# Splitting the expert scatter-add accumulator into even and odd halves, with new zeroing, load-back and residual steps

A Trainium2 kernel in raw Bass, reviewed for correctness before it was run.

## The reference

~~~python
import numpy as np
import jax
import jax.numpy as jnp
def _softmax(x, axis=-1):
    return jax.nn.softmax(x, axis=axis)
def _gelu(x):
    return jax.nn.gelu(x, approximate=True)
def _silu(x):
    return jax.nn.silu(x)
def _sigmoid(x):
    return jax.nn.sigmoid(x)
def _layernorm(x, axis=-1, eps=1e-05):
    m = jnp.mean(x, axis=axis, keepdims=True)
    v = jnp.var(x, axis=axis, keepdims=True)
    return (x - m) / jnp.sqrt(v + eps)
def _scatter_add(tgt, idx, src, axis=0):
    return tgt.at[idx].add(src)
def _segment_sum(src, seg, n):
    return jax.ops.segment_sum(src, seg, n)
kernel_name = 'mk_macaron_d1_jaxref_r8_874bb7'
def setup_inputs(seed: int=0):
    np.random.seed(seed)
    _w = jnp.asarray
    def _L0_attn_setup():
        import jax, jax.numpy as jnp
        import numpy as np
        B, T, C, NF = (8, 256, 128, 64)
        EPS = 1e-06
        def mmnorm(x):
            return x / (jnp.max(jnp.abs(x), axis=-1, keepdims=True) + EPS)
        def _scanner(y, x, freq_W, freq_b, out_W, out_b):
            z = jnp.concatenate([y, x], axis=-1)
            f = z @ freq_W + freq_b
            z = jnp.concatenate([jnp.sin(f), jnp.cos(f)], -1) @ out_W + out_b
            return mmnorm(z)
        key = jax.random.key(seed)
        ks = jax.random.split(key, 8)
        def w(k, shape, fan_in):
            return jax.random.normal(k, shape, jnp.float32) * (1.0 / np.sqrt(fan_in))
        return {'x': jax.random.normal(ks[0], (B, T, C), jnp.float32), 'attn_W': w(ks[1], (C, 2 * C), C), 'attn_b': jnp.zeros((2 * C,), jnp.float32), 'freq_W': w(ks[2], (2 * C, NF), 2 * C), 'freq_b': jnp.zeros((NF,), jnp.float32), 'out_W': w(ks[3], (2 * NF, C), 2 * NF), 'out_b': jnp.zeros((C,), jnp.float32), 'proj_W': w(ks[4], (C, C), C), 'proj_b': jnp.zeros((C,), jnp.float32), 'identity': jax.random.uniform(ks[5], (C,), jnp.float32)}
    _L0_attn_in = _L0_attn_setup()
    def _L0_ffn_setup():
        import jax, jax.numpy as jnp
        import numpy as np
        B, S, H, FF, E = (4, 512, 128, 512, 8)
        EPS = 1e-05
        key = jax.random.key(seed)
        ks = jax.random.split(key, 8)
        std = 0.02
        return {'x': jax.random.normal(ks[0], (B, S, H), jnp.float32), 'norm_weight': jnp.ones((H,), jnp.float32), 'router_w': jax.random.normal(ks[1], (E, H), jnp.float32) * std, 'router_b': jnp.zeros((E,), jnp.float32), 'fc1_w': jax.random.normal(ks[2], (E, FF, H), jnp.float32) * std, 'fc1_b': jnp.zeros((E, FF), jnp.float32), 'fc2_w': jax.random.normal(ks[3], (E, H, FF), jnp.float32) * std, 'fc2_b': jnp.zeros((E, H), jnp.float32)}
    _L0_ffn_in = _L0_ffn_setup()
    _d = {'L0_attn_x': _L0_attn_in['x'], 'L0_attn_attn_W': _L0_attn_in['attn_W'], 'L0_attn_attn_b': _L0_attn_in['attn_b'], 'L0_attn_freq_W': _L0_attn_in['freq_W'], 'L0_attn_freq_b': _L0_attn_in['freq_b'], 'L0_attn_out_W': _L0_attn_in['out_W'], 'L0_attn_out_b': _L0_attn_in['out_b'], 'L0_attn_proj_W': _L0_attn_in['proj_W'], 'L0_attn_proj_b': _L0_attn_in['proj_b'], 'L0_attn_identity': _L0_attn_in['identity'], 'L0_ffn_norm_weight': _L0_ffn_in['norm_weight'], 'L0_ffn_router_w': _L0_ffn_in['router_w'], 'L0_ffn_router_b': _L0_ffn_in['router_b'], 'L0_ffn_fc1_w': _L0_ffn_in['fc1_w'], 'L0_ffn_fc1_b': _L0_ffn_in['fc1_b'], 'L0_ffn_fc2_w': _L0_ffn_in['fc2_w'], 'L0_ffn_fc2_b': _L0_ffn_in['fc2_b']}
    _x0 = _d['L0_attn_x']
    _d['L0_attn_x'] = jax.random.normal(jax.random.fold_in(jax.random.key(seed), 1), (4, 512, 128), dtype=_x0.dtype)
    del _x0
    return _d
def reference(L0_attn_x, L0_attn_attn_W, L0_attn_attn_b, L0_attn_freq_W, L0_attn_freq_b, L0_attn_out_W, L0_attn_out_b, L0_attn_proj_W, L0_attn_proj_b, L0_attn_identity, L0_ffn_norm_weight, L0_ffn_router_w, L0_ffn_router_b, L0_ffn_fc1_w, L0_ffn_fc1_b, L0_ffn_fc2_w, L0_ffn_fc2_b):
    def _L0_attn_ref(x, attn_W, attn_b, freq_W, freq_b, out_W, out_b, proj_W, proj_b, identity):
        import jax, jax.numpy as jnp
        import numpy as np
        B, T, C, NF = (8, 256, 128, 64)
        EPS = 1e-06
        def mmnorm(x):
            return x / (jnp.max(jnp.abs(x), axis=-1, keepdims=True) + EPS)
        def _scanner(y, x, freq_W, freq_b, out_W, out_b):
            z = jnp.concatenate([y, x], axis=-1)
            f = z @ freq_W + freq_b
            z = jnp.concatenate([jnp.sin(f), jnp.cos(f)], -1) @ out_W + out_b
            return mmnorm(z)
        b, t, c = x.shape
        qv = x @ attn_W + attn_b
        q, v = (qv[..., :c], qv[..., c:])
        n = 1
        while n < t:
            prev = jnp.concatenate([jnp.broadcast_to(identity, (b, n, c)), q[:, :t - n]], axis=1)
            q = _scanner(prev, q, freq_W, freq_b, out_W, out_b)
            n *= 2
        Y = q * v
        return Y @ proj_W + proj_b
    def _L0_ffn_ref(x, norm_weight, router_w, router_b, fc1_w, fc1_b, fc2_w, fc2_b):
        import jax, jax.numpy as jnp
        import numpy as np
        B, S, H, FF, E = (4, 512, 128, 512, 8)
        EPS = 1e-05
        b, s, h = x.shape
        T = b * s
        e = router_w.shape[0]
        cap = T // e
        x_flat = x.reshape(T, h)
        xn = x_flat * jax.lax.rsqrt(jnp.mean(x_flat * x_flat, axis=-1, keepdims=True) + EPS) * norm_weight
        logits = xn @ router_w.T + router_b
        probs = jax.nn.softmax(logits, axis=-1)
        gates, idx = jax.lax.top_k(probs.T, cap)
        xe = xn[idx]
        hmid = jnp.einsum('ech,efh->ecf', xe, fc1_w) + fc1_b[:, None, :]
        hmid = jax.nn.gelu(hmid, approximate=False)
        ye = jnp.einsum('ecf,ehf->ech', hmid, fc2_w) + fc2_b[:, None, :]
        flat_idx = idx.reshape(-1)
        weighted = (ye * gates[..., None]).reshape(-1, h)
        out = jnp.zeros((T, h), x.dtype).at[flat_idx].add(weighted)
        gate_sums = jnp.zeros((T, 1), x.dtype).at[flat_idx].add(gates.reshape(-1, 1))
        out = out / jnp.maximum(gate_sums, 1e-09)
        return out.reshape(b, s, h)
    x = L0_attn_x
    x = x + 0.5 * _L0_ffn_ref(_layernorm(x, axis=-1), L0_ffn_norm_weight, L0_ffn_router_w, L0_ffn_router_b, L0_ffn_fc1_w, L0_ffn_fc1_b, L0_ffn_fc2_w, L0_ffn_fc2_b)
    x = x + _L0_attn_ref(_layernorm(x, axis=-1), L0_attn_attn_W, L0_attn_attn_b, L0_attn_freq_W, L0_attn_freq_b, L0_attn_out_W, L0_attn_out_b, L0_attn_proj_W, L0_attn_proj_b, L0_attn_identity)
    x = x + 0.5 * _L0_ffn_ref(_layernorm(x, axis=-1), L0_ffn_norm_weight, L0_ffn_router_w, L0_ffn_router_b, L0_ffn_fc1_w, L0_ffn_fc1_b, L0_ffn_fc2_w, L0_ffn_fc2_b)
    return x
_drawn_inputs = setup_inputs
def setup_inputs(seed=0):
    import zlib
    import numpy as np
    out = dict(_drawn_inputs(seed))
    spreads = {'L0_attn_attn_b': (0.0, 0.1),
     'L0_attn_freq_b': (0.0, 0.1),
     'L0_attn_out_b': (0.0, 0.1),
     'L0_attn_proj_b': (0.0, 0.1),
     'L0_ffn_norm_weight': (1.0, 0.2),
     'L0_ffn_router_b': (0.0, 0.763),
     'L0_ffn_fc1_b': (0.0, 0.441),
     'L0_ffn_fc2_b': (0.0, 0.1)}
    factors = {}
    for name, (base, spread) in spreads.items():
        noise = np.random.default_rng([zlib.crc32(name.encode()), seed]).standard_normal(out[name].shape)
        drawn = base * np.exp(spread * noise) if base else spread * noise
        out[name] = jnp.asarray(drawn.astype(out[name].dtype))
    for name, factor in factors.items():
        out[name] = (out[name] * factor).astype(out[name].dtype)
    return out
~~~

## The kernel before

This version passed the check below.

Parts that the change does not touch are left out, as marked.

~~~python
from contextlib import ExitStack
import numpy as np
import concourse.bass as bass
from concourse import mybir
BATCHES, SEQ, C = 4, 512, 128
P = 128
TOKENS = BATCHES * SEQ
TILES = TOKENS // P
TPB = SEQ // P
EXPERTS, FF = 8, 512
CAP = TOKENS // EXPERTS
FT = FF // P
CT = CAP // P
NF = 64
STEPS = (SEQ - 1).bit_length()
PAD = SEQ // 2
ROW = C + EXPERTS
BLOB = FF + FT * C + FT
LN_EPS, RMS_EPS, MM_EPS, GATE_EPS = 1e-5, 1e-5, 1e-6, 1e-9
PER_TURN = float(1.0 / (2.0 * np.pi))
ROUND = 1.5 * 2.0**23
TWO_PI = 6.283185
SHIFTS = [26, 22, 18, 14, 10, 6, 2]
DIGITS = len(SHIFTS)
LOW = 3
SIGN_TILES = 8
SIGN_SCALE = 2.0**60
SEGS = P // EXPERTS
ALU = mybir.AluOpType
ACT = mybir.ActivationFunctionType
# ... lines 31 to 34 left out
X = mybir.AxisListType.X
CF = {}
for _name, _width in (("ident", P), ("below", P), ("same", P), ("tile_of", TILES), ("slot", CAP), ("part", CT),
                      ("half", CT), ("parity", 2), ("third", 3), ("quarter", 1), ("base", 2)):
    CF[_name] = (sum(w for _, w in CF.values()), _width)
CF_WIDTH = sum(w for _, w in CF.values())
def constant_tables():
    f = np.zeros((P, CF_WIDTH), np.float32)
    at = {k: slice(o, o + w) for k, (o, w) in CF.items()}
    p = np.arange(P)
    e, g = p // SEGS, p % SEGS
    f[:, at["ident"]] = np.eye(P)
    f[:, at["below"]] = (e[:, None] == e[None]) & (g[:, None] < g[None])
    f[:, at["same"]] = e[:, None] == e[None]
    f[:, at["tile_of"]] = g[:, None] == np.arange(TILES)[None]
    f[:, at["slot"]] = np.arange(CAP)[None]
    f[:, at["part"]] = p[:, None] + P * np.arange(CT)[None]
    f[:, at["half"]] = f[:, at["part"]] + 0.5
    f[:, at["parity"]] = (e % 2)[:, None] == np.arange(2)[None]
    f[:, at["third"]] = p[:, None] == np.arange(3)[None]
    f[:, at["quarter"]] = (p >= NF)[:, None] * 0.25
    f[:, at["base"]] = (g * P)[:, None] * f[:, at["parity"]]
    i = np.zeros((P, 2 * DIGITS + 1 + LOW), np.int32)
    for d, s in enumerate(SHIFTS):
        i[:, d] = g << s
        i[:, DIGITS + d] = s
    i[:, 2 * DIGITS + 1:] = np.arange(1, LOW + 1)[None]
    return f, i
class Chain:
    def __init__(self, eng, sem):
# ... lines 65 to 67 left out
        self.n += 1
    def wait(self):
        self.eng.wait_ge(self.sem, self.base + self.n)
    def link(self, ins):
        self.mark(ins)
        self.wait()
def build(nc, x, attn_w, attn_b, freq_w, freq_b, out_w, out_b, proj_w, proj_b, identity,
          norm_w, router_wt, router_b, blob, fc2_b, const_f, const_i, out):
    ctx = ExitStack()
    with ctx:
        def sb(name, shape, dt=F32):
            return ctx.enter_context(nc.sbuf_tensor(name, shape, dt))
        def sem(name):
            return ctx.enter_context(nc.semaphore(name))
        rows_dram = [nc.dram_tensor(f"rows{k}", [TOKENS, ROW], F32, kind="Internal").ap() for k in range(2)]
        acc_dram = [nc.dram_tensor(f"acc{k}", [TOKENS, C], F32, kind="Internal").ap() for k in range(2)]
        cf = sb("cf", [P, CF_WIDTH])
        ci = sb("ci", [P, 2 * DIGITS + 1 + LOW], I32)
        def at_const(name):
            return CF[name][0], CF[name][0] + CF[name][1]
        def const(name):
            return cf[:, slice(*at_const(name))]
        ident = const("ident")
        xres = sb("xres", [P, TILES, C])
        normed = sb("normed", [P, TILES, ROW])
        stats = sb("stats", [P, TILES, 6])
        mv = sb("mv", [P, TILES, 2])
        newton = sb("newton", [P, 3, TILES])
        newton_b = sb("newton_b", [P, TILES])
        shift_by = sb("shift_by", [P, TILES])
        norm_col = sb("norm_col", [P, 1])
# ... lines 99 to 122 left out
        enough = sb("enough", [P, 1], BF16)
        compared = sb("compared", [P, TOKENS - SIGN_TILES * P], BF16)
        prob_t = sb("prob_t", [P, P])
        above = sb("above", [P, P])
# ... lines 127 to 138 left out
        same_bf = sb("same_bf", [P, P], BF16)
        before = sb("before", [P, EXPERTS * CT, P], BF16)
        token_in = sb("token_in", [P, EXPERTS * CT])
        token_f = sb("token_f", [P, EXPERTS * CT])
        token_i = sb("token_i", [P, EXPERTS * CT], I32)
        gate_sum = sb("gate_sum", [P, TILES])
        gate_cap = sb("gate_cap", [P, TILES])
        gate_rec = sb("gate_rec", [P, TILES])
        weights = sb("weights", [P, EXPERTS, BLOB])
        fc2_bias = sb("fc2_bias", [P, EXPERTS, C])
        taken = sb("taken", [P, EXPERTS, CT, ROW])
        taken_t = sb("taken_t", [P, 2, CAP])
        hidden = sb("hidden", [P, 2, FT, CAP])
        y_sum = sb("y_sum", [P, 2, CT, C])
        y_gated = sb("y_gated", [P, 4, CT, C])
        acc_sb = sb("acc_sb", [P, TILES, C])
        zeros = sb("zeros", [P, TPB * C])
        attn_w_sb = sb("attn_w_sb", [P, 2 * C])
        attn_b_sb = sb("attn_b_sb", [P, 2])
        freq_in = sb("freq_in", [P, 2, NF])
        freq_sb = sb("freq_sb", [P, 2, 2, NF])
        out_w_sb = sb("out_w_sb", [P, C])
        proj_w_sb = sb("proj_w_sb", [P, C])
        ident_col = sb("ident_col", [P, 1])
        freq_col = sb("freq_col", [P, 1])
        rows3 = sb("rows3", [3, 2, C])
        rest3 = sb("rest3", [3, 2, 2 * C])
        parts3 = sb("parts3", [3, 3, 2 * C], BF16)
        pick3 = sb("pick3", [3, 3, 2 * C])
        bias3 = sb("bias3", [3, 2, C], BF16)
        ones3 = sb("ones3", [3, P], BF16)
        phase = sb("phase", [P, 2, SEQ])
# ... lines 171 to 179 left out
        quad = ctx.enter_context(nc.psum_tensor("quad", [P, 4, SEQ], F32))
        bank = [ctx.enter_context(nc.psum_tensor(f"bank{i}", [P, SEQ], F32)) for i in range(4)]
        s_const = sem("s_const")
        s_x = [sem(f"s_x{b}") for b in range(BATCHES)]
        s_wts = sem("s_wts")
        s_zeros = sem("s_zeros")
        s_fc2_bias = sem("s_fc2_bias")
        s_expert = [sem(f"s_expert{e}") for e in range(EXPERTS)]
        s_pool = sem("s_pool")
        s_setup = sem("s_setup")
        s_attn_setup = sem("s_attn_setup")
        s_out = sem("s_out")
        s_dve = sem("s_dve")
        s_act = sem("s_act")
        ffn = []
        for k in range(2):
            f = {}
            for n in ("normed", "normed_act", "shift", "norm_ps", "norm_t", "logit", "centred", "exp", "prob",
                      "prob_et", "prob_ps", "prob_t", "wide", "odd", "cand_ps", "cand_neg", "needed", "low", "low_ps", "enough", "digit_ps", "cnt", "cnt_ps",
                      "pcnt", "pcnt_ps", "owner", "rank_ps", "token_act", "token", "gates", "gsum_ps", "rows",
                      "take_ps", "take_t", "hid_ps", "hid", "y_ps", "y", "acc", "res",
                      *(f"taken{e}" for e in range(EXPERTS)),
                      *(f"back{b}" for b in range(BATCHES))):
                f[n] = sem(f"s{k}_{n}")
            ffn.append(f)
        a_shift = sem("a_shift")
        a_normed = sem("a_normed")
        a_normed_act = sem("a_normed_act")
        a_norm_ps = sem("a_norm_ps")
        a_norm_t = sem("a_norm_t")
        a_qv_ps = sem("a_qv_ps")
        a_qv = sem("a_qv")
        a_f = sem("a_f")
        a_phase = sem("a_phase")
        a_turns = sem("a_turns")
        a_frac = sem("a_frac")
        a_waves = sem("a_waves")
        a_z = sem("a_z")
        a_qtok = sem("a_qtok")
        a_qt = sem("a_qt")
        a_q = sem("a_q")
        a_gated = sem("a_gated")
        a_proj = sem("a_proj")
        a_res = sem("a_res")
        own_tiles = TILES - SIGN_TILES
        block = ctx.enter_context(nc.Block())
        x_tiles = x.rearrange("b (t p) c -> p (b t) c", p=P)
        out_tiles = out.rearrange("b (t p) c -> p (b t) c", p=P)
        blob_e = blob.rearrange("(e p) n -> e p n", p=P)
        @block.sync
        def _(sp):
            for b in range(BATCHES):
                tiles = slice(b * TPB, (b + 1) * TPB)
                sp.dma_start(xres[:, tiles, :], x_tiles[:, tiles, :]).then_inc(s_x[b], 16)
            sp.dma_start(cf[:, :], const_f).then_inc(s_const, 16)
            sp.dma_start(ci[:, :], const_i).then_inc(s_const, 16)
            sp.dma_start(norm_col[:, :], norm_w.rearrange("(p a) -> p a", a=1)).then_inc(s_const, 16)
            sp.dma_start(router_sb[:, :], router_wt).then_inc(s_const, 16)
            sp.dma_start(router_bias[:, :], router_b.rearrange("(a e) -> a e", a=1).to_broadcast([P, EXPERTS]))\
              .then_inc(s_const, 16)
            sp.dma_start(attn_w_sb[:, :], attn_w).then_inc(s_wts, 16)
            sp.dma_start(attn_b_sb[:, :], attn_b).then_inc(s_wts, 16)
            sp.dma_start(freq_in[:, :, :], freq_w.rearrange("(h p) n -> p h n", p=P)).then_inc(s_wts, 16)
            sp.dma_start(out_w_sb[:, :], out_w).then_inc(s_wts, 16)
            sp.dma_start(proj_w_sb[:, :], proj_w).then_inc(s_wts, 16)
            sp.dma_start(ident_col[:, :], identity.rearrange("(p a) -> p a", a=1)).then_inc(s_wts, 16)
            for half in range(2):
                sp.dma_start(freq_col[half * NF:(half + 1) * NF, :], freq_b.rearrange("(p a) -> p a", a=1))\
                  .then_inc(s_wts, 16)
            for n, b in enumerate((out_b, proj_b)):
                sp.dma_start(rows3[:, n, :], b.rearrange("(a n) -> a n", a=1).to_broadcast([3, C])).then_inc(s_wts, 16)
            for k in range(2):
                f = ffn[k]
                sp.wait_ge(f["prob"], 1)
                sp.dma_start(rows_dram[k].rearrange("(t p) n -> p t n", p=P), normed[:, :, :]).then_inc(f["rows"], 16)
                if k == 0:
                    sp.dma_start(fc2_bias[:, :, :].rearrange("p e c -> p (e c)"),
                                 fc2_b.rearrange("(a e) c -> a (e c)", a=1).to_broadcast([P, EXPERTS * C]))\
                      .then_inc(s_fc2_bias, 16)
                    for e in range(EXPERTS):
                        sp.dma_start(weights[:, e, :], blob_e[e, :, :]).then_inc(s_expert[e], 16)
                sp.wait_ge(f["acc"], 16 * BATCHES + 32 * EXPERTS)
                for b in range(BATCHES):
                    tiles = slice(b * TPB, (b + 1) * TPB)
                    sp.dma_start(acc_sb[:, tiles, :], acc_dram[k].rearrange("(t p) c -> p t c", p=P)[:, tiles, :])\
                      .then_inc(f[f"back{b}"], 16)
            for b in range(BATCHES):
                tiles = slice(b * TPB, (b + 1) * TPB)
                sp.wait_ge(ffn[1]["res"], b + 1)
                sp.dma_start(out_tiles[:, tiles, :], xres[:, tiles, :]).then_inc(s_out, 16)
            sp.wait_ge(s_out, 16 * BATCHES)
        def attention_setup(chain):
            g = nc.gpsimd
            chain.eng.wait_ge(s_const, 16 * 5)
            chain.eng.wait_ge(s_wts, 16 * 10)
            g.tensor_copy(q[:, :, 0:PAD], ident_col[:, :].rearrange("p (a b) -> p a b", a=1)
                          .to_broadcast([P, BATCHES, PAD])).then_inc(s_attn_setup, 1)
            for d in range(2):
                g.tensor_scalar(freq_sb[:, :, d, :], freq_in[:, :, :], PER_TURN, None, ALU.mult)\
                    .then_inc(s_attn_setup, 1)
            chain.link(g.tensor_scalar(freq_col[:, :], freq_col[:, :], PER_TURN, None, ALU.mult))
            g.tensor_tensor(freq_col[:, :], freq_col[:, :], const("quarter"), ALU.add).then_inc(s_attn_setup, 1)
            rest = rows3[:, :, :].rearrange("p a c -> p (a c)")
            for n in range(3):
                chain.link(g.tensor_copy(parts3[:, n, :], rest))
                if n < 2:
                    chain.link(g.tensor_tensor(rest3[:, n, :], rest, parts3[:, n, :], ALU.subtract))
                    rest = rest3[:, n, :]
            third = cf[0:3, slice(*at_const("third"))]
            for n in range(3):
                chain.link(g.tensor_scalar(pick3[:, n, :], parts3[:, n, :], third[:, n:n + 1], None, ALU.mult))
            chain.link(g.tensor_tensor(pick3[:, 0, :], pick3[:, 0, :], pick3[:, 1, :], ALU.add))
            g.tensor_tensor(bias3[:, :, :].rearrange("p a c -> p (a c)"), pick3[:, 0, :], pick3[:, 2, :], ALU.add)\
                .then_inc(s_attn_setup, 1)
        @block.gpsimd
        def _(pool):
            chain = Chain(pool, s_pool)
            nc.gpsimd.memset(zeros[:, :], 0.0).then_inc(s_zeros, 1)
            nc.gpsimd.memset(ones3[:, :], 1.0).then_inc(s_setup, 1)
            pool.wait_ge(s_zeros, 1)
            for k in range(2):
                for b in range(BATCHES):
                    pool.dma_start(acc_dram[k].rearrange("(p t) c -> p (t c)", p=P)[:, b * TPB * C:(b + 1) * TPB * C],
                                   zeros[:, :]).then_inc(ffn[k]["acc"], 16)
            attention_setup(chain)
            def gather(f, k, e):
                pool.wait_ge(f["token"], e // 2 + 1)
                for c in range(CT):
                    n = e * CT + c
                    nc.gpsimd.indirect_dma_start(
                        out=taken[:, e, c, :], out_offset=None, in_=rows_dram[k],
                        in_offset=bass.IndirectOffsetOnAxis(ap=token_i[:, n:n + 1], axis=0))\
                      .then_inc(f[f"taken{e}"], 16)
            def scatter(f, k, e):
                pool.wait_ge(f["acc"], 16 * BATCHES + 32 * e)
                pool.wait_ge(f["y"], e + 1)
                for c in range(CT):
                    n = e * CT + c
                    nc.gpsimd.indirect_dma_start(
                        out=acc_dram[k], out_offset=bass.IndirectOffsetOnAxis(ap=token_i[:, n:n + 1], axis=0),
                        in_=y_gated[:, e % 4, c, :], in_offset=None, compute_op=ALU.add).then_inc(f["acc"], 16)
            for k in range(2):
                f = ffn[k]
                pool.wait_ge(f["rows"], 16)
                ahead = 6
                for e in range(ahead):
                    gather(f, k, e)
                for e in range(EXPERTS):
                    scatter(f, k, e)
                    if e + ahead < EXPERTS:
                        gather(f, k, e + ahead)
        @block.scalar
        def _(act):
            chain = Chain(act, s_act)
            def normalise_odd(b, ready):
                for g in range(b * TPB + 1, (b + 1) * TPB, 2):
                    ins = nc.scalar.activation(normed[:, g, 0:C], xres[:, g, :], ACT.Identity,
                                               bias=shift_by[:, g:g + 1], scale=newton[:, 1, g:g + 1])
                ins.then_inc(ready, 1)
            def ffn_act(k):
                f = ffn[k]
                nc.scalar.preload_act_table(ACT.Exp)
                act.wait_ge(f["shift"], 1)
                normalise_odd(0, f["normed_act"])
                normalise_odd(1, f["normed_act"])
                if k == 0:
                    act.wait_ge(s_const, 16 * 5)
                for b in range(BATCHES):
                    act.wait_ge(f["norm_ps"], b + 1)
# ... lines 349 to 359 left out
                for b in range(BATCHES):
                    tiles = slice(b * TPB, (b + 1) * TPB)
                    src = normed[:, tiles, C:ROW]
                    if b * TPB >= own_tiles:
                        act.wait_ge(f["odd"], 1)
                        src = prob_odd[:, b * TPB - own_tiles:(b + 1) * TPB - own_tiles, :].bitcast(F32)
                    nc.scalar.activation(
                        prob_wide[:, tiles, :, :],
                        src.rearrange("p t (e a) -> p t e a", a=1)
                        .to_broadcast([P, TPB, EXPERTS, SEGS]), ACT.Copy).then_inc(f["wide"], 1)
# ... lines 370 to 372 left out
                for d in range(DIGITS):
                    act.wait_ge(f["cand_neg"], d + 1)
                    chain.link(nc.scalar.activation(
                        signs[:, :], quad[:, :, :].rearrange("p a b -> p (a b)")[:, own_tiles * P:TOKENS], ACT.Sign,
                        bias=cand_neg[:, 0:1], scale=SIGN_SCALE, accum_out=sign_sum[:, :]))
                    nc.scalar.activation(needed[:, :], sign_sum[:, :], ACT.Copy, scale=-0.5,
                                         bias=float(CAP - SIGN_TILES * P / 2)).then_inc(f["needed"], 1)
                act.wait_ge(f["rank_ps"], 4)
                for m in range(2 * CT):
                    n = TILES - 2 * CT + m
                    nc.scalar.activation(before[:, n, 0:P - 1], quad[:, 3, m * P:(m + 1) * P - 1], ACT.Sign,
                                         bias=const("half")[:, m % CT:m % CT + 1], scale=-1.0,
                                         accum_out=token_in[:, n:n + 1])
                nc.scalar.activation(token_f[:, TILES - 2 * CT:TILES],
                                     quad[:, 3, :].rearrange("p (m t) -> p m t", t=P)[:, :, P - 1], ACT.Copy)\
                    .then_inc(f["token_act"], 1)
                for e in range(EXPERTS):
                    for half in range(2):
                        act.wait_ge(f["hid_ps"], 2 * e + half + 1)
                        for t in range(2):
                            ft = 2 * half + t
                            ins = nc.scalar.activation(
                                hidden[:, e % 2, ft, :], quad[:, 2 * (e % 2) + half, t * CAP:(t + 1) * CAP], ACT.Gelu,
                                bias=weights[:, e, FF + FT * C + ft:FF + FT * C + ft + 1])
                        ins.then_inc(f["hid"], 1)
            ffn_act(0)
            nc.scalar.preload_act_table(ACT.Sin)
# ... lines 400 to 450 left out
        def _(dve):
            chain = Chain(dve, s_dve)
            link = chain.link
            def token_stats(b):
# ... lines 455 to 457 left out
                for g in range(b * TPB, (b + 1) * TPB):
                    chain.mark(nc.vector.bn_aggr(mv[:, g, :], stats[:, g, :]))
            def inverse_root(half, mul, add, ready):
                tiles = half_tiles(half)
                val, y, y2 = newton[:, 0, tiles], newton[:, 1, tiles], newton[:, 2, tiles]
# ... lines 463 to 470 left out
                nc.vector.scalar_tensor_tensor(shift_by[:, tiles], mv[:, tiles, 0], -1.0, y, ALU.mult, ALU.mult)\
                    .then_inc(ready, 1)
            def normalise_even(half, ready):
                for b in (2 * half, 2 * half + 1):
                    for g in range(b * TPB, (b + 1) * TPB, 2):
                        ins = nc.vector.tensor_scalar(normed[:, g, 0:C], xres[:, g, :], mv[:, g, 0:1],
                                                      newton[:, 1, g:g + 1], ALU.subtract, ALU.mult)
                    ins.then_inc(ready, 1)
            def ffn_norm(k, half):
                inverse_root(half, 1.0 + RMS_EPS, LN_EPS * RMS_EPS, ffn[k]["shift"])
                normalise_even(half, ffn[k]["normed"])
            def over_tiles(a):
                return a.rearrange("p (t a) -> p t a", a=1).to_broadcast([P, TILES, EXPERTS])
            def ffn_dve(k):
# ... lines 485 to 535 left out
                for n in range(LOW):
                    nc.vector.tensor_scalar(low_reached[:, n, :], prob_t[:, :], cand_low[:, n:n + 1].bitcast(F32),
                                            None, ALU.is_ge, ALU.add, accum_out=low_cnt[:, n:n + 1])\
                        .then_inc(f["low"], 1)
                dve.wait_ge(f["low_ps"], 1)
                link(nc.vector.tensor_scalar(low_ok[:, :], bank[1][:, 24:24 + LOW], float(CAP), None,
                                             ALU.is_ge, ALU.add, accum_out=low_sum[:, :]))
                link(nc.vector.tensor_copy(digit[:, :], low_sum[:, :]))
                link(nc.vector.tensor_tensor(prefix[:, :], digit[:, :], prefix[:, :], ALU.bitwise_or))
                thr = prefix[:, :].bitcast(F32)
                chain.mark(nc.vector.tensor_scalar(above[:, :], prob_t[:, :], thr, None, ALU.is_gt, ALU.add,
                                                   accum_out=tile_cnt[:, 0:1]))
                nc.vector.tensor_scalar(equal[:, :], prob_t[:, :], thr, None, ALU.is_equal, ALU.add,
                                        accum_out=tile_cnt[:, 1:2]).then_inc(f["cnt"], 1)
                dve.wait_ge(f["cnt"], 1)
                link(nc.vector.tensor_tensor_scan(equal_rank[:, :], equal[:, :], equal[:, :], 0.0,
                                                  ALU.add, ALU.bypass))
                dve.wait_ge(f["cnt_ps"], 1)
                link(nc.vector.tensor_scalar(allowed[:, :], bank[1][:, 8:9], -1.0, float(CAP), ALU.mult, ALU.add))
                link(nc.vector.tensor_tensor(allowed[:, :], allowed[:, :], bank[1][:, 9:10], ALU.subtract))
                link(nc.vector.scalar_tensor_tensor(picked_eq[:, :], equal_rank[:, :], allowed[:, :], equal[:, :],
                                                    ALU.is_le, ALU.mult))
                nc.vector.scalar_tensor_tensor(picked[:, :], picked_eq[:, :], 1.0, above[:, :], ALU.mult, ALU.add,
                                               accum_out=tile_cnt[:, 2:3]).then_inc(f["pcnt"], 1)
                dve.wait_ge(f["pcnt"], 1)
                nc.vector.tensor_tensor(gates_t[:, :], prob_t[:, :], picked[:, :], ALU.mult).then_inc(f["gates"], 1)
                link(nc.vector.tensor_tensor_scan(rank[:, :], picked[:, :], picked[:, :], 0.0, ALU.add, ALU.bypass))
                dve.wait_ge(f["pcnt_ps"], 1)
                first_slot = bank[1][:, 16:17]
                for par in range(2):
                    nc.vector.tensor_scalar(ranks_bf[:, par, 0:P - 1], rank[:, 0:P - 1], first_slot,
                                            const("parity")[:, par:par + 1], ALU.add, ALU.mult)
                link(nc.vector.tensor_tensor(picked_end[:, :], first_slot, tile_cnt[:, 2:3], ALU.add))
                link(nc.vector.tensor_scalar(own[:, :], const("slot"), picked_end[:, :], None, ALU.is_lt))
                nc.vector.scalar_tensor_tensor(owner[:, :], const("slot"), first_slot, own[:, :],
                                               ALU.is_ge, ALU.mult).then_inc(f["owner"], 1)
                for n in range(4):
                    cols = slice(4 * n, 4 * n + 4)
                    if n < 3:
                        dve.wait_ge(f["rank_ps"], n + 1)
                        ranks = quad[:, n, :].rearrange("p (m t) -> p m t", t=P)
                        chain.mark(nc.vector.tensor_copy(token_f[:, cols], ranks[:, :, P - 1]))
                        for m in range(2 * CT):
                            chain.mark(nc.vector.tensor_scalar(
                                before[:, 4 * n + m, 0:P - 1], ranks[:, m, 0:P - 1],
                                const("part")[:, m % CT:m % CT + 1], None,
                                ALU.is_le, ALU.add, accum_out=token_in[:, 4 * n + m:4 * n + m + 1]))
                        chain.wait()
                    else:
                        dve.wait_ge(f["token_act"], 1)
                        link(nc.vector.tensor_scalar(token_in[:, cols], token_in[:, cols], 0.5, (P - 1) / 2,
                                                     ALU.mult, ALU.add))
                    nc.vector.tensor_tensor(token_i[:, cols], token_f[:, cols], token_in[:, cols],
                                            ALU.add).then_inc(f["token"], 1)
                dve.wait_ge(f["gsum_ps"], 1)
                link(nc.vector.tensor_scalar(gate_cap[:, :], bank[3][:, 0:TILES], GATE_EPS, None, ALU.max))
                link(nc.vector.reciprocal(gate_rec[:, :], gate_cap[:, :]))
                link(nc.vector.tensor_scalar(gate_sum[:, :], gate_rec[:, :], 0.5, None, ALU.mult))
                def evacuate(e):
                    dve.wait_ge(f["take_ps"], e + 1)
                    nc.vector.tensor_scalar(taken_t[:, e % 2, :], bank[e % 2][:, 0:CAP], norm_col[:, 0:1], None,
                                            ALU.mult).then_inc(f["take_t"], 1)
                def output(e):
                    dve.wait_ge(f["y_ps"], e + 1)
                    if e >= 4:
                        dve.wait_ge(f["acc"], 16 * BATCHES + 32 * (e - 3))
                    link(nc.vector.tensor_tensor(
                        y_sum[:, e % 2, :, :], bank[2 + e % 2][:, 0:CAP].rearrange("p (a c) -> p a c", a=CT),
                        fc2_bias[:, e, :].rearrange("p (a c) -> p a c", a=1).to_broadcast([P, CT, C]), ALU.add))
                    for c in range(CT):
                        ins = nc.vector.tensor_scalar(y_gated[:, e % 4, c, :], y_sum[:, e % 2, c, :],
                                                      taken[:, e, c, C + e:C + e + 1], None, ALU.mult)
                    ins.then_inc(f["y"], 1)
                if k == 0:
                    dve.wait_ge(s_fc2_bias, 16)
                evacuate(0)
                for e in range(1, EXPERTS):
                    evacuate(e)
                    if e >= 2:
                        output(e - 2)
                output(EXPERTS - 2)
                output(EXPERTS - 1)
            def residual(k, b):
                f = ffn[k]
                dve.wait_ge(f[f"back{b}"], 16)
                for g in range(b * TPB, (b + 1) * TPB):
                    ins = nc.vector.scalar_tensor_tensor(xres[:, g, :], acc_sb[:, g, :], gate_sum[:, g:g + 1],
                                                         xres[:, g, :], ALU.mult, ALU.add)
                    if g < (b + 1) * TPB - 1:
                        chain.mark(ins)
                ins.then_inc(f["res"], 1)
                dve.wait_ge(f["res"], b + 1)
            def half_tiles(half):
                return slice(half * TILES // 2, (half + 1) * TILES // 2)
            for half in range(2):
                for b in (2 * half, 2 * half + 1):
                    dve.wait_ge(s_x[b], 16)
                    token_stats(b)
                ffn_norm(0, half)
            dve.wait_ge(s_const, 16 * 5)
            nc.vector.tensor_copy(ranks_bf[:, :, P - 1], const("base"))
            nc.vector.tensor_copy(same_bf[:, :], const("same")).then_inc(s_setup, 1)
            ffn_dve(0)
            for half in range(2):
                for b in (2 * half, 2 * half + 1):
                    residual(0, b)
                    token_stats(b)
                inverse_root(half, 1.0, LN_EPS, a_shift)
                normalise_even(half, a_normed)
            def fractions(b, u, first=False):
                dve.wait_ge(a_turns, u + 1)
                if not first:
                    dve.wait_ge(a_waves, u - 1)
                nc.vector.scalar_tensor_tensor(frac[:, b % 2, :], turns[:, b % 2, :], -ROUND, phase[:, b % 2, :],
                                               ALU.add, ALU.subtract).then_inc(a_frac, 1)
            def unit_norm(b, u, first=False):
                z = quad[:, 2 + b % 2, :].rearrange("p (t c) -> p t c", c=C)
                dve.wait_ge(a_z, u + 1)
                link(nc.vector.tensor_reduce(z_max[:, b % 2, :], z, X, ALU.max, apply_absolute_value=True))
                link(nc.vector.tensor_scalar(z_max[:, b % 2, :], z_max[:, b % 2, :], MM_EPS, None, ALU.add))
                link(nc.vector.reciprocal(z_rec[:, b % 2, :], z_max[:, b % 2, :]))
                if not first:
# ... lines 658 to 683 left out
            def add_projected(b):
                dve.wait_ge(a_proj, b + 1)
                nc.vector.tensor_tensor(
                    xres[:, b * TPB:(b + 1) * TPB, :], bank[2 + b % 2][:, :].rearrange("p (t c) -> p t c", c=C),
                    xres[:, b * TPB:(b + 1) * TPB, :], ALU.add).then_inc(a_res, 1)
                dve.wait_ge(a_res, b + 1)
                token_stats(b)
            gate(0)
            gate(1)
            add_projected(0)
            gate(2)
            add_projected(1)
            gate(3)
            ffn_norm(1, 0)
            add_projected(2)
            add_projected(3)
            ffn_norm(1, 1)
            ffn_dve(1)
            for b in range(BATCHES):
                residual(1, b)
        @block.tensor
        def _(pe):
            def transposes(b, ready, ps_free=None):
                for t in range(TPB):
                    ins = nc.tensor.transpose(bank[b % 2][:, t * P:(t + 1) * P], normed[:, b * TPB + t, 0:C], ident)
                ins.then_inc(ready, 1)
            def ffn_pe(k):
                f = ffn[k]
                def logit_tiles(b):
                    pe.wait_ge(f["norm_t"], b + 1)
                    if k == 1 and b == 0:
                        pe.wait_ge(a_res, 3)
                    for t in range(TPB):
                        g = b * TPB + t
                        ins = nc.tensor.matmul(bank[2][:, g * EXPERTS:(g + 1) * EXPERTS],
# ... lines 719 to 757 left out
                for e in range(EXPERTS):
                    quarter = slice(32 * (e // 2), 32 * (e // 2) + 32)
                    for c in range(CT):
                        n = e * CT + c
                        ins = nc.tensor.matmul(quad[:, n // 4, (n % 4) * P:(n % 4 + 1) * P],
                                               owner[quarter, c * P:(c + 1) * P], ranks_bf[quarter, e % 2, :],
# ... lines 764 to 766 left out
                def take(e):
                    pe.wait_ge(f[f"taken{e}"], 32)
                    for c in range(CT):
                        ins = nc.tensor.transpose(bank[e % 2][:, c * P:(c + 1) * P], taken[:, e, c, 0:C], ident)
                    ins.then_inc(f["take_ps"], 1)
                def fc1(e):
                    pe.wait_ge(f["take_t"], e + 1)
                    if k == 0:
                        pe.wait_ge(s_expert[e], 16)
                    for ft in range(FT):
# ... lines 777 to 779 left out
                        if ft % 2:
                            ins.then_inc(f["hid_ps"], 1)
                def fc2(e):
                    if e >= 2:
                        pe.wait_ge(f["y"], e - 1)
                    for c in range(CT):
                        for ft in range(FT):
                            if c == 0 and ft % 2 == 0:
                                pe.wait_ge(f["hid"], 2 * e + ft // 2 + 1)
                            ins = nc.tensor.matmul(bank[2 + e % 2][:, c * P:(c + 1) * P],
                                                   hidden[:, e % 2, ft, c * P:(c + 1) * P],
                                                   weights[:, e, FF + ft * C:FF + (ft + 1) * C],
                                                   start=ft == 0, stop=ft == FT - 1)
                    ins.then_inc(f["y_ps"], 1)
                pe.wait_ge(f["token"], 4)
                take(0)
# ... lines 796 to 802 left out
                fc2(EXPERTS - 1)
            pe.wait_ge(s_const, 16 * 5)
            ffn_pe(0)
            for b in range(BATCHES):
# ... lines 807 to 816 left out
            def phases(b, u, shift, first=False):
# ... lines 818 to 827 left out
                nc.tensor.matmul(f_ps, freq_sb[:, 0, :, :].rearrange("p d n -> p (d n)"),
                                 q[:, b, bass.ds(PAD - shift, SEQ)], start=False, stop=True).then_inc(a_f, 1)
            def scanned(b, u, first=False):
                pe.wait_ge(a_waves, u + 1)
# ... lines 832 to 837 left out
                nc.tensor.matmul(z_ps, ones3[:, 0:P], bias3[:, 0:1, :].to_broadcast([3, TPB, C]),
                                 start=False, stop=True, skip_group_check=True).then_inc(a_z, 1)
            def back(b, u, first=False):
                pe.wait_ge(a_qtok, u + 1)
                if not first:
# ... lines 843 to 873 left out
_INS = ["x", "attn_w", "attn_b", "freq_w", "freq_b", "out_w", "out_b", "proj_w", "proj_b", "identity",
        "norm_w", "router_wt", "router_b", "blob", "fc2_b", "const_f", "const_i"]
def kernel(L0_attn_x, L0_attn_attn_W, L0_attn_attn_b, L0_attn_freq_W, L0_attn_freq_b, L0_attn_out_W, L0_attn_out_b,
# ... lines 877 to 891 left out
    for name, a in zip(_INS, data):
        a = np.ascontiguousarray(a)
        arrays[f"in_{name}"] = a
        args.append(nc.dram_tensor(f"in_{name}", a.shape, mybir.dt.from_np(a.dtype), kind="ExternalInput").ap())
    out = nc.dram_tensor("out", (BATCHES, SEQ, C), F32, kind="ExternalOutput").ap()
# ... lines 897 to 900 left out
~~~

## The change

The change gives each FFN pass two DRAM accumulators, one for even experts and one for odd, so that an expert's scatter-add waits only for the previous expert of its own parity. Each accumulator has its own semaphore, counted by `acc_done`. It is loaded back into its own half of `acc_sb`, and the residual is added in two passes so that the even half is handled while the last odd expert finishes. The separate `zeros` buffer goes away: the first half of `acc_sb` is cleared once and serves as the source of four whole-tensor zeroing DMAs.

~~~diff
--- before.py
+++ after.py
@@ -79,9 +79,10 @@
             return ctx.enter_context(nc.sbuf_tensor(name, shape, dt))
         def sem(name):
             return ctx.enter_context(nc.semaphore(name))
         rows_dram = [nc.dram_tensor(f"rows{k}", [TOKENS, ROW], F32, kind="Internal").ap() for k in range(2)]
-        acc_dram = [nc.dram_tensor(f"acc{k}", [TOKENS, C], F32, kind="Internal").ap() for k in range(2)]
+        acc_dram = [[nc.dram_tensor(f"acc{k}_{par}", [TOKENS, C], F32, kind="Internal").ap() for par in range(2)]
+                    for k in range(2)]
         cf = sb("cf", [P, CF_WIDTH])
         ci = sb("ci", [P, 2 * DIGITS + 1 + LOW], I32)
         def at_const(name):
             return CF[name][0], CF[name][0] + CF[name][1]
@@ -150,10 +151,9 @@
         taken_t = sb("taken_t", [P, 2, CAP])
         hidden = sb("hidden", [P, 2, FT, CAP])
         y_sum = sb("y_sum", [P, 2, CT, C])
         y_gated = sb("y_gated", [P, 4, CT, C])
-        acc_sb = sb("acc_sb", [P, TILES, C])
-        zeros = sb("zeros", [P, TPB * C])
+        acc_sb = sb("acc_sb", [P, 2, TILES, C])
         attn_w_sb = sb("attn_w_sb", [P, 2 * C])
         attn_b_sb = sb("attn_b_sb", [P, 2])
         freq_in = sb("freq_in", [P, 2, NF])
         freq_sb = sb("freq_sb", [P, 2, 2, NF])
@@ -196,11 +196,11 @@
             f = {}
             for n in ("normed", "normed_act", "shift", "norm_ps", "norm_t", "logit", "centred", "exp", "prob",
                       "prob_et", "prob_ps", "prob_t", "wide", "odd", "cand_ps", "cand_neg", "needed", "low", "low_ps", "enough", "digit_ps", "cnt", "cnt_ps",
                       "pcnt", "pcnt_ps", "owner", "rank_ps", "token_act", "token", "gates", "gsum_ps", "rows",
-                      "take_ps", "take_t", "hid_ps", "hid", "y_ps", "y", "acc", "res",
+                      "take_ps", "take_t", "hid_ps", "hid", "y_ps", "y", "acc0", "acc1", "res",
                       *(f"taken{e}" for e in range(EXPERTS)),
-                      *(f"back{b}" for b in range(BATCHES))):
+                      *(f"back{par}_{b}" for par in range(2) for b in range(BATCHES))):
                 f[n] = sem(f"s{k}_{n}")
             ffn.append(f)
         a_shift = sem("a_shift")
         a_normed = sem("a_normed")
@@ -221,8 +221,10 @@
         a_gated = sem("a_gated")
         a_proj = sem("a_proj")
         a_res = sem("a_res")
         own_tiles = TILES - SIGN_TILES
+        def acc_done(experts):
+            return 16 + 16 * CT * experts
         block = ctx.enter_context(nc.Block())
         x_tiles = x.rearrange("b (t p) c -> p (b t) c", p=P)
         out_tiles = out.rearrange("b (t p) c -> p (b t) c", p=P)
         blob_e = blob.rearrange("(e p) n -> e p n", p=P)
@@ -257,16 +259,18 @@
                                  fc2_b.rearrange("(a e) c -> a (e c)", a=1).to_broadcast([P, EXPERTS * C]))\
                       .then_inc(s_fc2_bias, 16)
                     for e in range(EXPERTS):
                         sp.dma_start(weights[:, e, :], blob_e[e, :, :]).then_inc(s_expert[e], 16)
-                sp.wait_ge(f["acc"], 16 * BATCHES + 32 * EXPERTS)
-                for b in range(BATCHES):
-                    tiles = slice(b * TPB, (b + 1) * TPB)
-                    sp.dma_start(acc_sb[:, tiles, :], acc_dram[k].rearrange("(t p) c -> p t c", p=P)[:, tiles, :])\
-                      .then_inc(f[f"back{b}"], 16)
+                for par in range(2):
+                    sp.wait_ge(f[f"acc{par}"], acc_done(EXPERTS // 2))
+                    for b in range(BATCHES):
+                        tiles = slice(b * TPB, (b + 1) * TPB)
+                        sp.dma_start(acc_sb[:, par, tiles, :],
+                                     acc_dram[k][par].rearrange("(t p) c -> p t c", p=P)[:, tiles, :])\
+                          .then_inc(f[f"back{par}_{b}"], 16)
             for b in range(BATCHES):
                 tiles = slice(b * TPB, (b + 1) * TPB)
-                sp.wait_ge(ffn[1]["res"], b + 1)
+                sp.wait_ge(ffn[1]["res"], BATCHES + b + 1)
                 sp.dma_start(out_tiles[:, tiles, :], xres[:, tiles, :]).then_inc(s_out, 16)
             sp.wait_ge(s_out, 16 * BATCHES)
         def attention_setup(chain):
             g = nc.gpsimd
@@ -293,15 +297,16 @@
                 .then_inc(s_attn_setup, 1)
         @block.gpsimd
         def _(pool):
             chain = Chain(pool, s_pool)
-            nc.gpsimd.memset(zeros[:, :], 0.0).then_inc(s_zeros, 1)
             nc.gpsimd.memset(ones3[:, :], 1.0).then_inc(s_setup, 1)
+            nc.gpsimd.memset(acc_sb[:, 0, :, :], 0.0).then_inc(s_zeros, 1)
             pool.wait_ge(s_zeros, 1)
+            pool.wait_ge(s_const, 16 * 5)
             for k in range(2):
-                for b in range(BATCHES):
-                    pool.dma_start(acc_dram[k].rearrange("(p t) c -> p (t c)", p=P)[:, b * TPB * C:(b + 1) * TPB * C],
-                                   zeros[:, :]).then_inc(ffn[k]["acc"], 16)
+                for par in range(2):
+                    pool.dma_start(acc_dram[k][par].rearrange("(p t) c -> p (t c)", p=P),
+                                   acc_sb[:, 0, :, :].rearrange("p t c -> p (t c)")).then_inc(ffn[k][f"acc{par}"], 16)
             attention_setup(chain)
             def gather(f, k, e):
                 pool.wait_ge(f["token"], e // 2 + 1)
                 for c in range(CT):
@@ -310,15 +315,15 @@
                         out=taken[:, e, c, :], out_offset=None, in_=rows_dram[k],
                         in_offset=bass.IndirectOffsetOnAxis(ap=token_i[:, n:n + 1], axis=0))\
                       .then_inc(f[f"taken{e}"], 16)
             def scatter(f, k, e):
-                pool.wait_ge(f["acc"], 16 * BATCHES + 32 * e)
+                pool.wait_ge(f[f"acc{e % 2}"], acc_done(e // 2))
                 pool.wait_ge(f["y"], e + 1)
                 for c in range(CT):
                     n = e * CT + c
                     nc.gpsimd.indirect_dma_start(
-                        out=acc_dram[k], out_offset=bass.IndirectOffsetOnAxis(ap=token_i[:, n:n + 1], axis=0),
-                        in_=y_gated[:, e % 4, c, :], in_offset=None, compute_op=ALU.add).then_inc(f["acc"], 16)
+                        out=acc_dram[k][e % 2], out_offset=bass.IndirectOffsetOnAxis(ap=token_i[:, n:n + 1], axis=0),
+                        in_=y_gated[:, e % 4, c, :], in_offset=None, compute_op=ALU.add).then_inc(f[f"acc{e % 2}"], 16)
             for k in range(2):
                 f = ffn[k]
                 pool.wait_ge(f["rows"], 16)
                 ahead = 6
@@ -597,9 +602,9 @@
                                             ALU.mult).then_inc(f["take_t"], 1)
                 def output(e):
                     dve.wait_ge(f["y_ps"], e + 1)
                     if e >= 4:
-                        dve.wait_ge(f["acc"], 16 * BATCHES + 32 * (e - 3))
+                        dve.wait_ge(f[f"acc{e % 2}"], acc_done(e // 2 - 1))
                     link(nc.vector.tensor_tensor(
                         y_sum[:, e % 2, :, :], bank[2 + e % 2][:, 0:CAP].rearrange("p (a c) -> p a c", a=CT),
                         fc2_bias[:, e, :].rearrange("p (a c) -> p a c", a=1).to_broadcast([P, CT, C]), ALU.add))
                     for c in range(CT):
@@ -614,18 +619,19 @@
                     if e >= 2:
                         output(e - 2)
                 output(EXPERTS - 2)
                 output(EXPERTS - 1)
-            def residual(k, b):
+            def residual(k, b, par):
                 f = ffn[k]
-                dve.wait_ge(f[f"back{b}"], 16)
+                dve.wait_ge(f[f"back{par}_{b}"], 16)
                 for g in range(b * TPB, (b + 1) * TPB):
-                    ins = nc.vector.scalar_tensor_tensor(xres[:, g, :], acc_sb[:, g, :], gate_sum[:, g:g + 1],
+                    ins = nc.vector.scalar_tensor_tensor(xres[:, g, :], acc_sb[:, par, g, :], gate_sum[:, g:g + 1],
                                                          xres[:, g, :], ALU.mult, ALU.add)
                     if g < (b + 1) * TPB - 1:
                         chain.mark(ins)
                 ins.then_inc(f["res"], 1)
-                dve.wait_ge(f["res"], b + 1)
+                if par:
+                    dve.wait_ge(f["res"], BATCHES + b + 1)
             def half_tiles(half):
                 return slice(half * TILES // 2, (half + 1) * TILES // 2)
             for half in range(2):
                 for b in (2 * half, 2 * half + 1):
@@ -635,11 +641,15 @@
             dve.wait_ge(s_const, 16 * 5)
             nc.vector.tensor_copy(ranks_bf[:, :, P - 1], const("base"))
             nc.vector.tensor_copy(same_bf[:, :], const("same")).then_inc(s_setup, 1)
             ffn_dve(0)
+            for b in range(BATCHES):
+                residual(0, b, 0)
             for half in range(2):
                 for b in (2 * half, 2 * half + 1):
-                    residual(0, b)
+                    if half == b == 0:
+                        dve.wait_ge(ffn[0]["res"], BATCHES)
+                    residual(0, b, 1)
                     token_stats(b)
                 inverse_root(half, 1.0, LN_EPS, a_shift)
                 normalise_even(half, a_normed)
             def fractions(b, u, first=False):
@@ -698,10 +708,13 @@
             add_projected(2)
             add_projected(3)
             ffn_norm(1, 1)
             ffn_dve(1)
-            for b in range(BATCHES):
-                residual(1, b)
+            for par in range(2):
+                if par:
+                    dve.wait_ge(ffn[1]["res"], BATCHES)
+                for b in range(BATCHES):
+                    residual(1, b, par)
         @block.tensor
         def _(pe):
             def transposes(b, ready, ps_free=None):
                 for t in range(TPB):
~~~

## The check

The check is the build for the chip, then a run in the instruction-level simulator with its race detector on. The run must end, and the outputs must be finite and agree with the reference within bounds. The ways it can end:

A. it passes
B. a data race: two accesses to the same memory (SBUF, PSUM or DRAM) that nothing orders, a PSUM bank conflict among them
C. a semaphore race: a wait that different increments can meet, or an increment or clear that is not ordered with a wait and can change what the wait sees
D. deadlock or hang: instructions wait on each other for ever, whether the build finds the cycle, the simulator stops, or the run times out
E. NaN or inf turns up in an output or on the way
F. wrong values: finite, but they differ from the reference by more than the check allows
G. a read of memory that was never written or still holds another tile's data, or an access out of bounds
H. the build refuses the kernel: no space, an operand or instruction that the hardware rules do not allow, or a check of the builder such as low-precision accumulation
I. the chip stops the program with an error

## The review, before the run

**Accumulator counts.** Each `acc{par}` gets 16 from its zeroing DMA and 32 from each of four experts, 144 in all. `acc_done(EXPERTS // 2)` is 16 + 16·2·4 = 144. `scatter(e)` waits for `acc_done(e // 2)`, which is 16, 48, 80 and 112 along each parity. The next expert of that parity is issued only after this wait, so no other set of increments can reach the value. Safe.

**DRAM accumulators.** Overlapping scatters now go to different tensors. The two `c` scatters of one expert share no token, as before. SP reads `acc_dram[k][par]` only after 144. Safe.

**`y_gated` reuse.** `output(e)` for e ≥ 4 waits for `acc_done(e // 2 - 1)`. For e = 4 and 5 that is 48, meaning experts 0 and 1 are done. For e = 6 and 7 it is 80, meaning experts 2 and 3 are done. Each is expert e − 4. Across passes, DVE has waited for both `back` sets, which follow 144 on both semaphores. Safe.

**`res`.** The par 0 pass gives 1 to 4 and the par 1 pass gives 5 to 8. DVE waits for `BATCHES` before the first par 1 read of `xres`, in both passes. `token_stats(b)` follows a wait for `BATCHES + b + 1`, and SP's output DMA uses the same value. Safe.

**Deadlock.** SP waits on acc0 and then acc1. Neither needs the load-back, and `ffn_dve` finishes `output(7)` before any `residual`. Pool's early wait on `s_const` depends only on SP loads that wait for nothing. Safe.

**Shapes and first writes.** The memset covers all 16·128 elements of `acc_sb[:, 0]`. Source and destination are both [128, 2048]. Pool waits for `s_zeros` before issuing. Safe.

**Space.** `acc_sb` grows by 8 KiB per partition and `zeros` gives back 2 KiB, a net 6 KiB. Ten semaphores are added, for 155 in all. Both look affordable, although some allocations are not shown.

**Numerics.** `x + g·a0 + g·a1` differs from the old sum only in rounding.

**`acc_sb[:, 0]` as zero source: the doubtful place.** Four pool DMAs read this half, for (k, par) = (0,0), (0,1), (1,0) and (1,1). In the k = 0 trip, SP overwrites it with `sp.dma_start(acc_sb[:, par, tiles, :], ...)` for par = 0. The only relevant wait is `sp.wait_ge(f["acc0"], acc_done(EXPERTS // 2))` on `ffn[0]`. The four readers fare as follows:

- (0,0): its 16 is part of the 144. Ordered.
- (0,1): pool waits for `ffn[0]["acc1"]` in `scatter(1)`. It issues `scatter(6)` later, and acc0 cannot reach 144 without that scatter. Ordered transitively.
- (1,0) and (1,1): they increment `ffn[1]["acc0"]` and `ffn[1]["acc1"]`. The first waits on those are in the k = 1 scatters, long after SP's write. No semaphore path reaches SP.

The old code had no such hazard, because `zeros` was never written again. The new one is a write after read on 8 KiB per partition between two DMA queues.

In time, the zeroing of 1 MiB each ends long before the first pass does, so the values would very probably be right. The only ordering argument is that the scatters follow the zeroing DMAs on the same pool queue. The Trainium skill, "DMA: Bandwidth & Descriptors", says that a later descriptor's completion on one queue of one engine implies the earlier one has finished reading. The same page names the completion semaphore as the ordering a kernel author has. A detector that credits queue order would stay quiet; one that follows semaphores alone reports the pair. The old kernel does not settle which, since every DMA dependency visible there is met by a full count.

A pool wait for 16 on both `ffn[1]` accumulators before the k = 0 scatters would close it. A zero source that is never overwritten would too.

This buffer deserves the least trust.

A 0.36, B 0.51, C 0.02, D 0.01, E 0.01, F 0.02, G 0.01, H 0.05, I 0.01

Forecast: B

## The result

The version passed the check.

## Why

**Zero source overwritten later.** `acc_sb[:, 0, :, :]` is read by four zeroing DMAs on the pool queue. It is later written by `sp.dma_start(acc_sb[:, par, tiles, :],` at `par` 0 of the k = 0 trip, after a wait for 144 on `ffn[0]["acc0"]`.

The (0,0) DMA supplies 16 of that 144. The (0,1) DMA is covered because `scatter(1)` waits for 16 on `acc1`, and `scatter(6)`, which the 144 needs, comes later in the pool stream.

The two k = 1 DMAs increment `ffn[1]` semaphores that nothing before SP's write waits for. Queue order covers them. All four zeroing DMAs precede the scatters in pool program order, and the danger is only a read finishing late. "DMA: Bandwidth & Descriptors" in the Trainium skill says that, within one queue of one DMA engine, completion of a later descriptor means an earlier one has finished reading. It also says that only one software-generated queue is allocated and that all 16 engines post an increment whatever the shape. So the 144 contains, from every engine, completions behind the zeroing reads.

A slip here would be to issue the k = 1 zeroing from another engine's queue. This argument would then be gone.

**Counts per parity.** The total is 16 + 4·32 = 144, which equals `acc_done(EXPERTS // 2)`. `scatter` waits for 16, 48, 80 and 112, and the next two increments of that parity are issued only after each wait. `acc_done(e)` instead of `acc_done(e // 2)` would ask for 48 on `acc1` at e = 1, where only the zeroing DMA's 16 can have arrived, and the kernel would hang there.

**Zeroed DRAM.** The first scatter of each parity waits for `acc_done(0)`, which is 16. That is the full count of the one zeroing DMA. This matters because queue order does not promise that an earlier write has landed.

**Slots of `y_gated`.** `dve.wait_ge(f[f"acc{e % 2}"], acc_done(e // 2 - 1))` waits for 48 at e = 4 and 5 and for 80 at e = 6 and 7. In each case expert e − 4 has finished. One less would give 48 at e = 6, which covers expert 0 but not expert 2, whose slot is rewritten.

**Two passes over `xres`.** The `par` 0 pass brings `res` to 4. DVE waits for `BATCHES` before the `par` 1 pass in both trips. `if half == b == 0:` is true once, ahead of the first such read. The output DMA waits for `BATCHES + b + 1`. Had it kept `b + 1`, the even pass alone would have met it and the odd half could have been missing from the output.

**Reload of `acc_sb` in the k = 1 trip.** SP first waits for 144 on `ffn[1]["acc0"]`. That needs the k = 1 scatters, which wait for the `y` that DVE raises in `ffn_dve(1)`. DVE gets there only after `res` has reached 8 in the k = 0 trip, so its reads of the old contents are over.

**Not settled.** The pass does not show why the race detector stayed quiet on the k = 1 zeroing reads. It may credit queue order, or it may find the pair ordered or apart in another way. A run with those two DMAs on another queue was not run.

## On a chip

The overwrite of `acc_sb[:, 0]` rests on pool queue order for the two k = 1 zeroing reads. The Trainium skill page "DMA: Bandwidth & Descriptors" supports that order for reads, and in the code the k = 0 scatters up to expert 6 are issued in between. No chip run is shown.

## The review in hindsight

The review forecast B, and the version passed. It closed the counts, the slots, `res` and the space correctly, and it found the one unusual dependency.

The sentence "one that follows semaphores alone reports the pair" is a conditional, and the run does not refute it. What went wrong is the weight: the review gave the larger share to a detector of that kind, though nothing shown describes the detector so.

The review had just quoted the rule on which the pair's safety rests: a later completion on the same queue of the same DMA engine implies that the earlier descriptor has finished reading. The hazard it had named was a write after read, so the finished read was all that was needed. The opposing statement, that the completion semaphore is the ordering an author has, follows on that page from the case of a DMA that reads what an earlier DMA wrote. That is not this case, but the page words its advice for any dependent DMA, so the review was right to weigh it.

The code showed the rest. The zeroing DMAs are `pool.dma_start`, and the scatters that feed SP's 144 are `nc.gpsimd.indirect_dma_start`, later in the same stream. The review did name pool queue order as the one argument. It did not add that one software queue is allocated and that all 16 engines post an increment, which carries that order into `acc0` for every engine. That would have argued for A, without settling how the detector treats the pair.

## What to carry to other kernels

When a buffer that a DMA reads is reused later, first settle whether the danger is an unfinished read or an unfinished write. By the skill page, a later descriptor's completion on the same queue of the same DMA engine means that the earlier one has finished reading, not that it has finished writing, and it says nothing of the other DMA engines. So check which queue and which DMA engines each transfer uses, and where a write is at stake or the engines differ, look for a wait that covers the earlier DMA, such as one on its own full count. When one counter is split by parity, recompute every wait from the new per-counter total, those of the far consumers and the slot-reuse waits included.
